# A change to a kernel

A Trainium2 kernel in Tile for eight cores. Each change is traced through the code before it is run; then its result is given, and at the end why.

## The reference

~~~python
import numpy as np
import jax
import jax.numpy as jnp
def _softmax(x, axis=-1):
    return jax.nn.softmax(x, axis=axis)
def _gelu(x):
    return jax.nn.gelu(x, approximate=True)
def _silu(x):
    return jax.nn.silu(x)
def _sigmoid(x):
    return jax.nn.sigmoid(x)
def _layernorm(x, axis=-1, eps=1e-05):
    m = jnp.mean(x, axis=axis, keepdims=True)
    v = jnp.var(x, axis=axis, keepdims=True)
    return (x - m) / jnp.sqrt(v + eps)
def _scatter_add(tgt, idx, src, axis=0):
    return tgt.at[idx].add(src)
def _segment_sum(src, seg, n):
    return jax.ops.segment_sum(src, seg, n)
kernel_name = 'mk_rec_standalone_d1_rec_r8_a6d737'
def setup_float32(seed: int=0):
    np.random.seed(seed)
    _w = jnp.asarray
    def _rec_inputs():
        import jax
        import jax.numpy as jnp
        _rk = jax.random.key(0)
        r_x = -0.000112629 + 1.00026 * jax.random.normal(jax.random.fold_in(_rk, 1), (1024, 50, 300), jnp.float32)
        r_label_embedding = -1.64977e-06 + 0.999867 * jax.random.normal(jax.random.fold_in(_rk, 2), (1024, 200, 300), jnp.float32)
        return (r_x, r_label_embedding)
    r_x, r_label_embedding = _rec_inputs()
    def _L0_rec_setup():
        import jax, jax.numpy as jnp
        import numpy as np
        E, U, C, T, N, B, K = (300, 300, 4, 8, 50, 512, 200)
        P = E * (E - 1) // 2
        PAD = jnp.float32(-2 ** 32 + 1)
        def _attn_pool(x, mask, w_a, b_a, w_b):
            score = jnp.exp((x @ w_a + b_a) @ w_b)
            score = jnp.where(mask == 0, PAD, score)
            p = jax.nn.softmax(score, axis=1)
            return jnp.einsum('bne,bn->be', x, p[..., 0])
        key = jax.random.key(0)
        ks = jax.random.split(key, 20)
        s = 0.02
        return {'x': jax.random.normal(ks[0], (B, N, E), jnp.float32), 'label_embedding': jax.random.normal(ks[1], (B, K, U), jnp.float32), 'w1': jax.random.normal(ks[2], (E, T), jnp.float32) * s, 'b1': jnp.zeros((T,), jnp.float32), 'w2': jax.random.normal(ks[3], (T, 1), jnp.float32) * s, 'w3': jax.random.normal(ks[4], (E, T), jnp.float32) * s, 'b3': jnp.zeros((T,), jnp.float32), 'w4': jax.random.normal(ks[5], (T, 1), jnp.float32) * s, 'w5': jax.random.normal(ks[6], (2 * E, E), jnp.float32) * s, 'b5': jnp.zeros((E,), jnp.float32), 'w6': jax.random.normal(ks[7], (E, E), jnp.float32) * s, 'b6': jnp.zeros((E,), jnp.float32), 'w7': jax.random.normal(ks[8], (P, E), jnp.float32) * s, 'b7': jnp.zeros((E,), jnp.float32), 'w8': jax.random.normal(ks[9], (2 * E, U), jnp.float32) * s, 'b8': jnp.zeros((U,), jnp.float32), 'v': jax.random.uniform(ks[10], (E, C), jnp.float32)}
    _L0_rec_all = _L0_rec_setup()
    _L0_rec_in = {k: v for k, v in _L0_rec_all.items() if k in ('w1', 'b1', 'w2', 'w3', 'b3', 'w4', 'w5', 'b5', 'w6', 'b6', 'w7', 'b7', 'w8', 'b8', 'v')}
    del _L0_rec_all
    return {'r_x': r_x, 'r_label_embedding': r_label_embedding, 'L0_rec_w1': _L0_rec_in['w1'], 'L0_rec_b1': _L0_rec_in['b1'], 'L0_rec_w2': _L0_rec_in['w2'], 'L0_rec_w3': _L0_rec_in['w3'], 'L0_rec_b3': _L0_rec_in['b3'], 'L0_rec_w4': _L0_rec_in['w4'], 'L0_rec_w5': _L0_rec_in['w5'], 'L0_rec_b5': _L0_rec_in['b5'], 'L0_rec_w6': _L0_rec_in['w6'], 'L0_rec_b6': _L0_rec_in['b6'], 'L0_rec_w7': _L0_rec_in['w7'], 'L0_rec_b7': _L0_rec_in['b7'], 'L0_rec_w8': _L0_rec_in['w8'], 'L0_rec_b8': _L0_rec_in['b8'], 'L0_rec_v': _L0_rec_in['v']}
def reference_float32(r_x, r_label_embedding, L0_rec_w1, L0_rec_b1, L0_rec_w2, L0_rec_w3, L0_rec_b3, L0_rec_w4, L0_rec_w5, L0_rec_b5, L0_rec_w6, L0_rec_b6, L0_rec_w7, L0_rec_b7, L0_rec_w8, L0_rec_b8, L0_rec_v):
    import jax
    import jax.numpy as jnp
    def _L0_rec_ref(x, label_embedding, w1, b1, w2, w3, b3, w4, w5, b5, w6, b6, w7, b7, w8, b8, v):
        import jax, jax.numpy as jnp
        import numpy as np
        E, U, C, T, N, B, K = (300, 300, 4, 8, 50, 512, 200)
        P = E * (E - 1) // 2
        PAD = jnp.float32(-2 ** 32 + 1)
        def _attn_pool(x, mask, w_a, b_a, w_b):
            score = jnp.exp((x @ w_a + b_a) @ w_b)
            score = jnp.where(mask == 0, PAD, score)
            p = jax.nn.softmax(score, axis=1)
            return jnp.einsum('bne,bn->be', x, p[..., 0])
        mask = jnp.sign(jnp.sum(jnp.abs(x), axis=2))[..., None]
        q1 = _attn_pool(x, mask, w1, b1, w2)
        q2 = _attn_pool(x, mask, w3, b3, w4)
        h = jnp.concatenate([q1, q2], axis=1) @ w5 + b5
        f6 = h @ w6 + b6
        iu, ju = jnp.triu_indices(E, k=1)
        g = (v @ v.T)[iu, ju]
        cross = h[:, iu] * h[:, ju] * g
        f7 = cross @ w7 + b7
        out8 = jnp.concatenate([f6, f7], axis=1) @ w8 + b8
        return jnp.einsum('bu,bku->bk', out8, label_embedding)
    y = _L0_rec_ref(r_x, r_label_embedding, L0_rec_w1, L0_rec_b1, L0_rec_w2, L0_rec_w3, L0_rec_b3, L0_rec_w4, L0_rec_w5, L0_rec_b5, L0_rec_w6, L0_rec_b6, L0_rec_w7, L0_rec_b7, L0_rec_w8, L0_rec_b8, L0_rec_v)
    return y
_drawn_inputs = setup_float32
def setup_float32(seed=0):
    import zlib
    import numpy as np
    out = dict(_drawn_inputs(seed))
    spreads = {'L0_rec_b1': (0.0, 0.8),
     'L0_rec_b3': (0.0, 0.8),
     'L0_rec_b5': (0.0, 0.1),
     'L0_rec_b6': (0.0, 0.1),
     'L0_rec_b7': (0.0, 0.1),
     'L0_rec_b8': (0.0, 0.1)}
    factors = {'L0_rec_w1': 8.0, 'L0_rec_w2': 8.0, 'L0_rec_w3': 8.0, 'L0_rec_w4': 8.0}
    for name, (base, spread) in spreads.items():
        noise = np.random.default_rng([zlib.crc32(name.encode()), seed]).standard_normal(out[name].shape)
        drawn = base * np.exp(spread * noise) if base else spread * noise
        out[name] = jnp.asarray(drawn.astype(out[name].dtype))
    for name, factor in factors.items():
        out[name] = (out[name] * factor).astype(out[name].dtype)
    return out
def setup_inputs():
    return {k: jnp.asarray(v).astype(jnp.bfloat16) for k, v in setup_float32(0).items()}
def reference(**inputs):
    out = reference_float32(**{k: v.astype(jnp.float32) for k, v in inputs.items()})
    return jax.tree.map(lambda v: v.astype(jnp.bfloat16), out)
~~~

## The kernel

This version passes the check below.

~~~python
import numpy as np
import ml_dtypes
import concourse.bass as bass
from concourse import mybir
from concourse.masks import make_identity
dt = mybir.dt
BF = dt.bfloat16
F32 = dt.float32
OP = mybir.AluOpType
AF = mybir.ActivationFunctionType
AX = mybir.AxisListType
S8 = ("core_a", "core_b", "hbm")
GROUPS = [list(range(8))]
E = 300
T, R = 6, 8
PAD = -4294967295.0
SPLIT = [(4, 12)] * 7 + [(5, 5)]
PIECES = ((0, 4), (4, 7), (7, 8))
def input_shard_spec():
    return {"r_x": (S8, None, None), "r_label_embedding": (S8, None, None)}
def _tables():
    blocks = []
    for jb in range(38):
        lo, hi = 1 + R * jb, min(R * jb + R, 299)
        j0 = min(lo, 292)
        for ib in range(50):
            i0 = T * ib
            if i0 >= hi:
                continue
            blocks.append((i0, j0, lo, hi))
    assert len(blocks) <= 1024
    idx = np.zeros((8, 128, 4 + T), np.int32)
    msk = np.zeros((8, 128, T, R), np.float32)
    for n in range(1024):
        c, p = n % 8, n // 8
        i0, j0, lo, hi = blocks[n] if n < len(blocks) else (0, 1, 1, 0)
        idx[c, p, 0], idx[c, p, 1], idx[c, p, 8], idx[c, p, 9] = i0, j0, E + i0, E + j0
        for a in range(T):
            i = i0 + a
            idx[c, p, 2 + a] = i * (599 - i) // 2 + j0 - i - 1
            for t in range(R):
                j = j0 + t
                if lo <= j <= hi and i < j:
                    msk[c, p, a, t] = 1.0
    assert idx.min() >= 0 and idx[:, :, 2:8].max() + R <= 44850
    return idx, msk
def kernel(tc, ins, outs):
    nc = tc.nc
    x, lab, w7 = ins["r_x"], ins["r_label_embedding"], ins["L0_rec_w7"]
    W = {k: ins["L0_rec_" + k] for k in ("w1", "b1", "w2", "w3", "b3", "w4", "w5", "b5", "w6", "b6", "b7", "w8", "b8", "v")}
    idx_np, msk_np = _tables()
    idx_d = nc.inline_tensor(idx_np, name="pair_idx")
    msk_d = nc.inline_tensor(msk_np, name="pair_msk")
    cst = np.zeros((128, 128 + 128), np.float32)
    for p in range(128):
        cst[p, (p % 16) * 8:(p % 16) * 8 + 8] = 1.0
        cst[p, 128 + (p % 8) * 16 + p // 8] = 1.0
    cst_d = nc.inline_tensor(cst.astype(ml_dtypes.bfloat16), name="sel_cst")
    bm_np = np.zeros((100, 2), np.float32)
    bm_np[:50, 0] = 1.0
    bm_np[50:, 1] = 1.0
    bm_d = nc.inline_tensor(bm_np, name="half_msk")
    hdr = [nc.dram_tensor(f"h_all{q}", [2, E, 256], BF) for q in range(2)]
    with (
        tc.sbuf_pool(name="const", bufs=1) as cp,
        tc.sbuf_pool(name="work", bufs=2) as wk,
        tc.psum_pool(name="ps", bufs=1) as pp,
    ):
        mine = [cp.tile([16, hi - lo, 200], BF, name=f"mine{lo}") for lo, hi in PIECES]
        every = [nc.dram_tensor(f"res_all{lo}", [8, hi - lo, 16, 200], BF) for lo, hi in PIECES]
        frs = [cp.tile([128, E], BF, name=f"fr{s}") for s in range(8)]
        with (
            tc.collective(
                replica_groups=GROUPS,
                shared_outs=[h[:, :, :] for h in hdr] + [f[:] for f in frs] + [e[:, :, :, :] for e in every],
                sems=10 + len(PIECES),
            ) as cc,
        ):
            _body(tc, nc, cc, cp, wk, pp, x, lab, w7, W, idx_d, msk_d, cst_d, bm_d, hdr, mine, every, frs, outs)
def _body(tc, nc, cc, cp, wk, pp, x, lab, w7, W, idx_d, msk_d, cst_d, bm_d, hdr, mine, every, frs, outs):
    V, A, G, P, SP = nc.vector, nc.scalar, nc.gpsimd, nc.tensor, nc.sync
    big = lambda nm: wk.tile([128, 25, E], BF, name=nm, tag="big", bufs=4)
    def psum(shape, dtype, nm, tag="mm", bufs=3):
        return pp.tile(shape, dtype, name=nm, tag=tag, bufs=bufs)
    xq = []
    def load_x(q, parts):
        xt = big(f"xt{q}")[0:100, 0:16, :]
        for lo, hi in parts:
            d = SP.dma_start(out=xt[:, lo:hi, :], in_=x[32 * q + 2 * lo:32 * q + 2 * hi].rearrange("(g t) n e -> (t n) g e", t=2))
        xq.append(xt)
        return d
    w13 = cp.tile([100, 2, 3, 8], BF, name="w13")
    w24 = cp.tile([8, 2], BF, name="w24")
    b13 = cp.tile([8, 2], BF, name="b13")
    it = cp.tile([128, 4 + T], dt.int32, name="it")
    with nc.allow_non_contiguous_dma(reason="small weights"):
        for h, (a, b) in enumerate((("w1", "w2"), ("w3", "w4"))):
            A.dma_start(out=w13[:, h], in_=W[a][:, :].rearrange("(c p) t -> p c t", p=100))
        A.dma_start(out=w24[:, 0:1], in_=W["w2"][:, :])
        load_x(0, ((0, 8), (8, 16)))
        SP.dma_start(out=w24[:, 1:2], in_=W["w4"][:, :])
        load_x(1, ((0, 16),))
        pid = G.partition_id()
        G.dma_start(out=it[:], in_=idx_d[bass.ds(pid, 1), :, :].rearrange("a p n -> (a p) n"))
        for h in range(2):
            G.dma_start(out=b13[:, h:h + 1], in_=W["b1" if h == 0 else "b3"][:].rearrange("(t o) -> t o", o=1))
    w5 = cp.tile([100, 6 * E + 28], BF, name="w5")
    SP.dma_start(out=w5[:, 0:6 * E].rearrange("p (c e) -> p c e", c=6), in_=W["w5"][:, :].rearrange("(c p) e -> p c e", p=100))
    load_x(2, ((0, 16),))
    load_x(3, ((0, 16),))
    bm = cp.tile([100, 2], F32, name="bm")
    SP.dma_start(out=bm[:], in_=bm_d[:, :])
    br = cp.tile([9, 100], BF, name="br")
    for k, b in enumerate(("b5", "b6", "b7")):
        SP.dma_start(out=br[3 * k:3 * k + 3, :], in_=W[b][:].rearrange("(c e) -> c e", c=3))
    mk = cp.tile([128, T, R], F32, name="mk")
    pid2 = SP.partition_id()
    SP.dma_start(out=mk[:], in_=msk_d[bass.ds(pid2, 1), :, :, :].rearrange("a p n m -> (a p) n m"))
    cs = cp.tile([128, 256], BF, name="cs")
    SP.dma_start(out=cs[:], in_=cst_d[:, :])
    b8 = cp.tile([1, E], BF, name="b8")
    SP.dma_start(out=b8[:], in_=W["b8"][:].rearrange("(o e) -> o e", o=1))
    w6 = cp.tile([100, 3, E], BF, name="w6")
    SP.dma_start(out=w6[:], in_=W["w6"][:, :].rearrange("(c p) e -> p c e", p=100))
    w8 = cp.tile([100, 6, E], BF, name="w8")
    SP.dma_start(out=w8[:], in_=W["w8"][:, :].rearrange("(c p) e -> p c e", p=100))
    sel = cs[:, 0:128]
    gat = cs[:, 128:256].rearrange("p (g b) -> p g b", g=8)
    lts = []
    st = {}
    def load_label(s_, gate):
        lt = big(f"lt{s_}")
        for lo, hi in ((0, 13), (13, 25)):
            d = SP.dma_start(out=lt[:, lo:hi, :], in_=lab[16 * s_:16 * (s_ + 1), :, :].rearrange("b (g k) u -> (b g) k u", g=8)[:, lo:hi, :])
            if lo == 0:
                tc.add_manual_dep(d.ins, gate.ins.name, mybir.DependencyInfo(mybir.DependencyClass.Sync, mybir.DependencyReason.DATA), reason="keep the DMA queues short for the exchanges")
        lts.append(lt)
    with tc.manual_schedule():
        warm = cp.tile([128, 512], BF, name="warm")
        V.memset(warm[:], 0.0)
        ones = cp.tile([1, 128], BF, name="ones")
        V.memset(ones[:], 1.0)
        ident = cp.tile([128, 128], BF, name="ident")
        make_identity(nc, ident[:])
        idf = cp.tile([100, 100], F32, name="idf")
        make_identity(nc, idf[:])
        V.memset(w5[:, 6 * E:], 0.0)
        xTs = [cp.tile([100, 828], BF, name=f"xT{k}") for k in range(6)]
        for xT in xTs:
            V.memset(xT[:, 800:], 0.0)
        tl = cp.tile([1, 8], F32, name="tl")
        A.activation(tl[:], ones[0:1, 0:8], AF.Exp)
        pw_ = psum([128, 512], F32, "pwarm", "acc", 2)
        def busy(n):
            for _ in range(n):
                P.matmul(pw_[:], lhsT=warm[:, 0:128], rhs=warm[:], start=True, stop=True)
        busy(9)
        pbds = [cp.tile([100, 4, 288], BF, name=f"pbd{q}") for q in range(2)]
        for q in range(2):
            G.memset(pbds[q][:], 0.0)
        vi = cp.tile([128, T * 4], BF, name="vi")
        vj = cp.tile([128, R * 4], BF, name="vj")
        off = lambda k: bass.IndirectOffsetOnAxis(ap=it[:, k:k + 1], axis=0)
        G.indirect_dma_start(out=vi[:], out_offset=None, in_=W["v"][:, :], in_offset=off(0))
        G.indirect_dma_start(out=vj[:], out_offset=None, in_=W["v"][:, :], in_offset=off(1))
        wt = [cp.tile([128, R, E], BF, name=f"wt{a}") for a in range(T)]
        def load_w7(a):
            st["w7", a] = G.indirect_dma_start(out=wt[a][:].rearrange("p r e -> p (r e)"), out_offset=None, in_=w7[:, :], in_offset=off(2 + a))
        for a in range(5):
            load_w7(a)
        gp = cp.tile([128, T, R, 4], F32, name="gp")
        vj4 = vj[:].rearrange("p (r c) -> p r c", c=4)
        for a in range(T):
            G.tensor_tensor(out=gp[:, a], in0=vj4, in1=vi[:, None, a * 4:(a + 1) * 4].to_broadcast([128, R, 4]), op=OP.mult)
        sela = cp.tile([128, 128, 8], BF, name="sela")
        G.tensor_copy(sela[:], ident[:, :, None].to_broadcast([128, 128, 8]))
        gg = cp.tile([128, T, R], F32, name="gg")
        def pair_g():
            V.tensor_reduce(out=gg[:], in_=gp[:], axis=AX.X, op=OP.add)
            V.tensor_tensor(out=gg[:], in0=gg[:], in1=mk[:], op=OP.mult)
        todo = {0: [], 1: [], 2: []}
        for a_ in range(T):
            for t_ in range(R):
                todo[2 if t_ == 6 else 1 if t_ == 4 else 0].append((a_, t_))
        def scale(eng, n):
            for _ in range(min(n, len(todo[eng]))):
                a, t = todo[eng].pop(0)
                o, sc = wt[a][:, t, :], gg[:, a, t:t + 1]
                if eng == 2:
                    G.tensor_scalar(o, o, sc, None, op0=OP.mult)
                elif eng == 1:
                    A.activation(o, o, AF.Copy, scale=sc)
                else:
                    V.tensor_scalar(o, o, sc, None, op0=OP.mult)
        wab = cp.tile([100, 3, 2, 2], BF, name="wab")
        bz = cp.tile([64, 1], F32, name="bz")
        bT = cp.tile([100, 9], F32, name="bT")
        def score_weights():
            pm = psum([128, 512], F32, "pm")
            wT = cp.tile([8, 2, E], BF, name="wT")
            for h in range(2):
                pw = psum([8, 3, 100], BF, "pw")
                for c in range(3):
                    P.transpose(pw[:, c, :], w13[:, h, c, :], ident[0:100, 0:100])
                V.tensor_copy(wT[:, h, :].rearrange("t (c e) -> t c e", c=3), pw[:])
            for h in range(2):
                for c in range(3):
                    P.matmul(pm[0:100, h * 3 + c:h * 3 + c + 1], lhsT=wT[:, h, c * 100:(c + 1) * 100], rhs=w24[:, h:h + 1], start=True, stop=True)
            pmv = pm[0:100, 0:6].rearrange("p (h c) -> p c h", c=3)
            V.tensor_copy(wab[:, :, :, 0], pmv)
            V.tensor_tensor(out=wab[:, :, :, 1], in0=pmv, in1=wab[:, :, :, 0], op=OP.subtract)
        def score_bias():
            b13x = cp.tile([8, 2, 2, 32], BF, name="b13x")
            V.memset(b13x[:], 0.0)
            for h in range(2):
                V.tensor_copy(b13x[:, h, h, :], b13[:, h:h + 1].to_broadcast([8, 32]))
            pm = psum([64, 1], F32, "pmb")
            for h in range(2):
                P.matmul(pm[:], lhsT=b13x[:, h].rearrange("t a b -> t (a b)"), rhs=w24[:, h:h + 1], start=(h == 0), stop=(h == 1))
            V.tensor_copy(bz[:], pm[:])
        def bias_T():
            pbt = psum([100, 9], BF, "pbt")
            P.transpose(pbt[:], br[:], ident[0:9, 0:9])
            V.tensor_copy(bT[:], pbt[:])
        def tr(u):
            q, hf = u // 2, u % 2
            for c in range(3):
                pt = psum([100, 8, 100], BF, "pt", "res", 1) if c == 2 else psum([100, 8, 100], BF, "pt", "tp", 2)
                if c == 2:
                    busy(1)
                for g in range(8):
                    P.transpose(pt[:, g, :], xq[q][:, 8 * hf + g, c * 100:(c + 1) * 100], ident[0:100, 0:100])
                xT = xTs[3 * hf + c][:, 0:800].rearrange("p (g m) -> p g m", g=8)
                if c == 1 and hf == 0:
                    V.tensor_copy(xT, pt[:])
                else:
                    A.copy(xT, pt[:])
        def score(u):
            if u % 4 == 0:
                st["sc", u // 4] = psum([128, 32, 2, 2], F32, "sc")
            sc = st["sc", u // 4]
            for g in range(8):
                for c in range(3):
                    P.matmul(sc[:, 8 * (u % 4) + g], lhsT=xTs[3 * (u % 2) + c][:, g * 100:g * 100 + 128], rhs=wab[:, c].rearrange("p h l -> p (h l)"), start=(c == 0), stop=(c == 2))
        def mask_ops(q):
            xu = xq[q].bitcast(dt.uint16)
            if q % 2 == 0:
                st["am", q // 2] = wk.tile([100, 32], F32, name="am")
                st["zz", q // 2] = wk.tile([100, 2, 2, 32], F32, name="zz")
            am, zz = st["am", q // 2], st["zz", q // 2]
            mm = wk.tile([100, 16, 284], dt.uint16, name="mm", tag="prod")
            flat = mm[:].rearrange("p g n -> p (g n)")
            m1, m2, m3, m4 = [flat[:, 16 * o:16 * (o + n)].rearrange("p (g n) -> p g n", g=16) for o, n in ((0, 150), (150, 76), (226, 38), (264, 20))]
            V.tensor_tensor(out=m1, in0=xu[:, :, 0:150], in1=xu[:, :, 150:300], op=OP.bitwise_or)
            yield
            V.tensor_tensor(out=m2, in0=m1[:, :, 0:76], in1=m1[:, :, 74:150], op=OP.bitwise_or)
            yield
            V.tensor_tensor(out=m3, in0=m2[:, :, 0:38], in1=m2[:, :, 38:76], op=OP.bitwise_or)
            yield
            V.tensor_tensor(out=m4, in0=m3[:, :, 0:20], in1=m3[:, :, 18:38], op=OP.bitwise_or)
            yield
            V.tensor_scalar(m4, m4, 0x7FFF, None, op0=OP.bitwise_and)
            yield
            V.tensor_reduce(out=am[:, 16 * (q % 2):16 * (q % 2) + 16], in_=m4, axis=AX.X, op=OP.max)
            yield
            if q % 2 == 1:
                V.tensor_scalar(zz[:, 1], am[:, None, :].to_broadcast([100, 2, 32]), 0.0, PAD, op0=OP.is_equal, op1=OP.mult)
            yield
        def step(gen, n=1):
            for _ in range(n):
                next(gen, None)
        def zsum(q):
            V.tensor_reduce(out=st["zz", q][:, 0].rearrange("p h g -> p g h"), in_=st["sc", q][0:100], axis=AX.X, op=OP.add)
        def z0(q):
            zz = st["zz", q]
            zt = psum([64, 2, 100], F32, "zt")
            for k in range(2):
                P.transpose(zt[:, k, :], zz[:, k].rearrange("p h g -> p (h g)"), idf[:])
            s = wk.tile([64, 100], F32, name="s")
            A.activation(s[:], zt[:, 0, :], AF.Exp, bias=bz[:])
            st["s", q] = s, zt
        def z1(q):
            s, zt = st["s", q]
            s2 = wk.tile([64, 2, 50], F32, name="s2")
            nm = wk.tile([64, 2], F32, name="nm")
            for t in range(2):
                V.tensor_tensor_reduce(out=s2[:, t], in0=zt[:, 1, 50 * t:50 * t + 50], in1=s[:, 50 * t:50 * t + 50], scale=-1.0, scalar=3.0e38, op0=OP.add, op1=OP.min, accum_out=nm[:, t:t + 1])
            pe = wk.tile([64, 2, 50], F32, name="pe")
            sm = wk.tile([64, 2], F32, name="sm")
            for t in range(2):
                A.activation(pe[:, t, :], s2[:, t], AF.Exp, scale=-1.0, bias=nm[:, t:t + 1], accum_out=sm[:, t:t + 1])
            st["pe", q] = pe, sm
        def z2(q):
            pe, sm = st["pe", q]
            rs = wk.tile([64, 2], F32, name="rs")
            V.reciprocal(rs[:], sm[:])
            pb = wk.tile([64, 2, 50], BF, name="pb")
            V.tensor_tensor(out=pb[:], in0=pe[:], in1=rs[:, :, None].to_broadcast([64, 2, 50]), op=OP.mult)
            st["pb", q] = pb
        def z3(q):
            pb = st["pb", q]
            ptr = psum([100, 2, 32], BF, "ptr")
            P.transpose(ptr[:].rearrange("p h g -> p (h g)"), pb[:].rearrange("p t n -> p (t n)"), ident[0:64, 0:64])
            pv = pbds[q][:].rearrange("p j (i x) -> p j i x", x=36)
            for t in range(2):
                V.tensor_scalar(pv[:, :, :, 2 * t:2 * t + 2], ptr[:].rearrange("p h (j i) -> p j i h", j=4), bm[:, t:t + 1], None, op0=OP.mult)
        def pool_q(q):
            pq = psum([128, E], F32, "pq", "acc", 2)
            for i in range(8):
                for j in range(4):
                    g = 8 * j + i
                    P.matmul(pq[32 * j:32 * j + 32, :], lhsT=pbds[q][:, j, 32 * i:32 * i + 32], rhs=xq[2 * q + g // 16][:, g % 16, :], start=(i == 0), stop=(i == 7), tile_position=(0, 32 * j), skip_group_check=True)
            qs = wk.tile([128, E], BF, name="qs")
            A.copy(qs[:], pq[:])
            st["qs", q] = qs
        def q_tr(q):
            qs = st["qs", q]
            pt = psum([100, 3, 128], BF, "qt")
            for c in range(3):
                P.transpose(pt[:, c, :], qs[:, c * 100:(c + 1) * 100], ident[:])
            qT = wk.tile([100, 2, 3, 64], BF, name="qT")
            pv = pt[:].rearrange("p c (b h) -> p h c b", h=2)
            V.tensor_copy(qT[:, 0], pv[:, 0])
            A.copy(qT[:, 1], pv[:, 1])
            st["qT", q] = qT
        hT = cp.tile([100, 3, 128], BF, name="hT")
        def dense_h(q):
            qT = st["qT", q]
            ph = psum([128, 3, 64], F32, "ph")
            for c in range(3):
                for k in range(6):
                    P.matmul(ph[:, c, :], lhsT=w5[:, k * E + c * 100:k * E + c * 100 + 128], rhs=qT[:, k // 3, k % 3, :], start=(k == 0), stop=(k == 5))
            hq = wk.tile([100, 2, 3, 32], BF, name="hq")
            V.tensor_tensor(out=hq[:].rearrange("p f c b -> p c f b"), in0=ph[0:100].rearrange("p c (f b) -> p c f b", f=2), in1=bT[:, 0:3, None, None].to_broadcast([100, 3, 2, 32]), op=OP.add)
            inc = cc.remote_dma_broadcast_einops(hdr[q][:, :, :].rearrange("f (c p) (r b) -> f c p r b", c=3, r=8), hq[:], remote_sem=cc.sems[q], repeat="R p f c b -> S f c p R b")
            cc.wait_inc(cc.sems[q], inc, acquire=[hdr[q][:, :, :]])
            A.copy(hT[:, :, 64 * q:64 * (q + 1)].rearrange("p c (f b) -> p f c b", f=2), hq[:])
        hab = {}
        def expand(k):
            src = hdr[k // 2][:, :, :].rearrange("f e n -> (f e) n")
            ha = cp.tile([128, T, 256], BF, name=f"ha{k}")
            hb = cp.tile([128, R, 256], BF, name=f"hb{k}")
            o = (8, 9) if k % 2 else (0, 1)
            st["ha", k] = G.indirect_dma_start(out=ha[:].rearrange("p t b -> p (t b)"), out_offset=None, in_=src, in_offset=off(o[0]))
            G.indirect_dma_start(out=hb[:].rearrange("p t b -> p (t b)"), out_offset=None, in_=src, in_offset=off(o[1]))
            hab[k] = ha, hb
        xas = {}
        def make_xa(s_, a):
            q, hf = s_ // 2, s_ % 2
            ha, hb = hab[q]
            xa = wk.tile([128, R, 128], BF, name="xa", bufs=8)
            bv = hb[:].rearrange("p t (r f b) -> p t r f b", r=8, f=2)[:, :, :, hf, :]
            av = ha[:].rearrange("p t (r f b) -> p t r f b", r=8, f=2)[:, :, :, hf, :]
            V.tensor_tensor(out=xa[:].rearrange("p t (r b) -> p t r b", r=8), in0=bv, in1=av[:, a:a + 1].to_broadcast([128, R, 8, 16]), op=OP.mult)
            xas[s_, a] = xa
        ms = [mask_ops(q) for q in range(4)]
        tr(0)
        tr(1)
        busy(1)
        score_weights()
        step(ms[0], 7)
        busy(2)
        score(0)
        busy(1)
        tr(2)
        step(ms[1], 2)
        score(1)
        busy(1)
        tr(3)
        step(ms[1], 5)
        score(2)
        busy(1)
        tr(4)
        step(ms[2], 1)
        score(3)
        zsum(0)
        busy(1)
        tr(5)
        score_bias()
        z0(0)
        step(ms[2], 1)
        z1(0)
        step(ms[2], 2)
        score(4)
        z2(0)
        busy(1)
        tr(6)
        step(ms[2], 3)
        bias_T()
        z3(0)
        score(5)
        busy(1)
        pool_q(0)
        step(ms[3], 1)
        busy(2)
        q_tr(0)
        step(ms[3], 1)
        busy(2)
        dense_h(0)
        expand(0)
        load_w7(5)
        expand(1)
        tr(7)
        step(ms[3], 5)
        pair_g()
        score(6)
        busy(1)
        score(7)
        scale(0, 4)
        zsum(1)
        busy(2)
        z0(1)
        scale(0, 3)
        z1(1)
        scale(0, 4)
        scale(1, 1)
        z2(1)
        busy(8)
        z3(1)
        scale(0, 6)
        scale(1, 2)
        busy(2)
        pool_q(1)
        scale(2, 4)
        busy(3)
        q_tr(1)
        scale(0, 6)
        scale(1, 1)
        busy(2)
        dense_h(1)
        make_xa(0, 0)
        make_xa(0, 1)
        scale(0, 3)
        make_xa(0, 2)
        scale(0, 4)
        make_xa(0, 3)
        scale(0, 6)
        scale(2, 2)
        scale(1, 2)
        expand(2)
        expand(3)
        def cross_mm(s_, a):
            if a == 0:
                st["pf", s_] = psum([128, E], F32, "pf", "acc", 2)
            for t in range(R):
                P.matmul(st["pf", s_][:], lhsT=xas[s_, a][:, t, :], rhs=wt[a][:, t, :], start=(a == 0 and t == 0), stop=(a == T - 1 and t == R - 1))
        def send_f(s_):
            fs = wk.tile([128, E], BF, name="fs")
            A.copy(fs[:], st["pf", s_][:])
            sem = cc.sems[2 + s_]
            inc = cc.remote_dma_broadcast_einops(frs[s_][:], fs[:], remote_sem=sem, rearrange="R (S b) e -> S (R b) e")
            cc.wait_inc(sem, inc, acquire=[frs[s_][:]])
        base = cp.tile([128, E], BF, name="base")
        def make_base():
            f6 = cp.tile([100, 3, 128], BF, name="f6")
            pf6 = psum([100, 3, 128], F32, "pf6")
            for c in range(3):
                for k in range(3):
                    P.matmul(pf6[:, c, :], lhsT=w6[:, k, c * 100:(c + 1) * 100], rhs=hT[:, k, :], start=(k == 0), stop=(k == 2))
            V.tensor_tensor(out=f6[:], in0=pf6[:], in1=bT[:, 3:6, None].to_broadcast([100, 3, 128]), op=OP.add)
            bTb = cp.tile([100, 3], BF, name="bTb")
            V.tensor_copy(bTb[:], bT[:, 6:9])
            pbo = psum([1, E], F32, "pbo")
            for c in range(3):
                P.matmul(pbo[:], lhsT=bTb[:, c:c + 1], rhs=w8[:, 3 + c, :], start=(c == 0), stop=(c == 2))
            bo = cp.tile([1, E], BF, name="bo")
            V.tensor_tensor(out=bo[:], in0=pbo[:], in1=b8[:], op=OP.add)
            st["base"] = f6, bo
        def make_base2():
            f6, bo = st["base"]
            pb = psum([128, E], F32, "pbase")
            for c in range(3):
                P.matmul(pb[:], lhsT=f6[:, c, :], rhs=w8[:, c, :], start=(c == 0), stop=False)
            P.matmul(pb[:], lhsT=ones[:], rhs=bo[:], start=False, stop=True)
            A.copy(base[:], pb[:])
        def out8_a(s_):
            pT = psum([100, 3, 128], F32, "pT")
            for c in range(3):
                P.matmul(pT[:, c, :], lhsT=frs[s_][:, c * 100:(c + 1) * 100], rhs=sel, start=True, stop=True)
            f7 = wk.tile([100, 3, 128], BF, name="f7")
            st["f7i", s_] = A.copy(f7[:], pT[:])
            st["f7", s_] = f7
        def out8_b(s_):
            f7 = st["f7", s_]
            po = psum([128, E], F32, "po")
            P.matmul(po[:], lhsT=sela[:, 16 * s_:16 * s_ + 16, :].rearrange("p b g -> p (b g)"), rhs=base[:], start=True, stop=False)
            for c in range(3):
                P.matmul(po[:], lhsT=f7[:, c, :], rhs=w8[:, 3 + c, :], start=False, stop=(c == 2))
            ob = wk.tile([128, E], BF, name="ob")
            A.copy(ob[:], po[:])
            st["ob", s_] = ob
            st["rr", s_] = wk.tile([128, 25], F32, name="rr", bufs=4)
            st["prod", s_] = wk.tile([128, 16, E], BF, name="prod", tag="prod")
        def lab_pool(s_):
            lt, ob, prod = lts[s_], st["ob", s_], st["prod", s_]
            NA, NP = SPLIT[s_]
            for k in range(NA, NA + NP, 2):
                n = min(2, NA + NP - k)
                G.tensor_tensor(out=prod[:, k:k + n, :], in0=lt[:, k:k + n, :], in1=ob[:, None, :].to_broadcast([128, n, E]), op=OP.mult)
        def lab_mul(s_):
            lt, ob, prod = lts[s_], st["ob", s_], st["prod", s_]
            NA = SPLIT[s_][0]
            V.tensor_tensor(out=prod[:, 0:NA, :], in0=lt[:, 0:NA, :], in1=ob[:, None, :].to_broadcast([128, NA, E]), op=OP.mult)
        def lab_ttr(s_, lo, hi):
            lt, ob, rr = lts[s_], st["ob", s_], st["rr", s_]
            for k in range(25 - hi, 25 - lo):
                junk = wk.tile([128, E], BF, name="junk")
                V.tensor_tensor_reduce(out=junk[:], in0=lt[:, k, :], in1=ob[:], scale=1.0, scalar=0.0, op0=OP.mult, op1=OP.add, accum_out=rr[:, k:k + 1])
        def lab_acc(s_, lo, hi):
            prod, rr = st["prod", s_], st["rr", s_]
            for k in range(lo, hi):
                junk2 = wk.tile([128, E], BF, name="junk2")
                A.activation(junk2[:], prod[:, k, :], AF.Copy, accum_out=rr[:, k:k + 1])
        def finish_lab(s_):
            rb = wk.tile([128, 25], BF, name="rb")
            V.tensor_copy(rb[:], st["rr", s_][:])
            pres = psum([16, 200], F32, "pres", "res", 1)
            for g in range(8):
                P.matmul(pres[:, g * 25:(g + 1) * 25], lhsT=gat[:, g, :], rhs=rb[:], start=True, stop=True)
            for i, (lo, hi) in enumerate(PIECES):
                if lo <= s_ < hi:
                    A.copy(mine[i][:, s_ - lo, :], pres[:])
                if s_ == hi - 1:
                    sem = cc.sems[10 + i]
                    inc = cc.remote_dma_broadcast_einops(every[i][:, :, :, :], mine[i][:], remote_sem=sem, repeat="R p s f -> S R s p f")
                    cc.wait_inc(sem, inc, acquire=[every[i][:, :, :, :]])
                    SP.dma_start(out=outs[0][:, :].rearrange("(r s p) k -> r s (p k)", p=16, s=8)[:, lo:hi, :], in_=every[i][:, :, :, :].rearrange("r s p k -> r s (p k)"))
        make_xa(0, 4)
        make_xa(0, 5)
        load_label(0, st["ha", 0])
        load_label(1, st["ha", 2])
        for s_ in range(8):
            nx = s_ + 1 < 8
            for a in range(T):
                cross_mm(s_, a)
                if a == 0:
                    if s_ >= 3:
                        finish_lab(s_ - 3)
                    if s_ >= 2:
                        lab_ttr(s_ - 2, 6, 9)
                        lab_acc(s_ - 2, 4, 10)
                if nx and a < 4:
                    for k in ((0, 1), (2,), (3,), (4,))[a]:
                        make_xa(s_ + 1, k)
                if a == 3 and s_ == 0:
                    make_base()
                if a == 5 and s_ == 0:
                    make_base2()
                if a == 2 and s_ >= 1:
                    out8_a(s_ - 1)
                    if s_ + 1 < 8:
                        load_label(s_ + 1, st["f7i", s_ - 1])
                    if s_ >= 2:
                        lab_acc(s_ - 2, 10, 13)
                if a == 3 and s_ >= 1:
                    out8_b(s_ - 1)
                    if s_ >= 2:
                        lab_acc(s_ - 2, 13, 16)
                    lab_mul(s_ - 1)
                    lab_pool(s_ - 1)
                    lab_ttr(s_ - 1, 0, 1)
                if a == 4 and nx:
                    make_xa(s_ + 1, 5)
                if a == 4 and s_ >= 1:
                    lab_ttr(s_ - 1, 1, 6)
                    lab_acc(s_ - 1, 0, 4)
            send_f(s_)
        finish_lab(5)
        lab_ttr(6, 6, 9)
        lab_acc(6, 4, 8)
        out8_a(7)
        lab_acc(6, 8, 10)
        out8_b(7)
        lab_mul(7)
        lab_pool(7)
        lab_ttr(7, 0, 15)
        lab_acc(6, 10, 16)
        finish_lab(6)
        lab_acc(7, 0, 10)
        finish_lab(7)
~~~

## The check

Each version is built for the chip and then run in the instruction-level simulator with its race detector on. The run must end, and the outputs must be finite and agree with the reference within bounds. A version can fail by a data race, a semaphore race, a deadlock, NaN or inf, wrong values, a read of memory that it has not written, or a refusal by the build. The simulator fills memory that was never written with NaN and refuses most reads of bytes that still belong to an earlier tile. Tile gives a tile its slot at its first write; tiles of one tag take their slots in the order in which the code first writes them, while other ready work may be reordered; a deadlock over slots is found when the kernel is built.

## Change 1, to the kernel above

~~~diff
--- before.py
+++ after.py
@@ -14,7 +14,7 @@
 E = 300
 T, R = 6, 8
 PAD = -4294967295.0
-SPLIT = [(4, 12)] * 7 + [(5, 5)]
+SPLIT = [(4, 12)] * 5 + [(4, 10), (5, 6), (6, 6)]
 PIECES = ((0, 4), (4, 7), (7, 8))
 def input_shard_spec():
     return {"r_x": (S8, None, None), "r_label_embedding": (S8, None, None)}
@@ -120,12 +120,14 @@
     SP.dma_start(out=cs[:], in_=cst_d[:, :])
     b8 = cp.tile([1, E], BF, name="b8")
     SP.dma_start(out=b8[:], in_=W["b8"][:].rearrange("(o e) -> o e", o=1))
-    w6 = cp.tile([100, 3, E], BF, name="w6")
-    SP.dma_start(out=w6[:], in_=W["w6"][:, :].rearrange("(c p) e -> p c e", p=100))
-    w8 = cp.tile([100, 6, E], BF, name="w8")
-    SP.dma_start(out=w8[:], in_=W["w8"][:, :].rearrange("(c p) e -> p c e", p=100))
     sel = cs[:, 0:128]
     gat = cs[:, 128:256].rearrange("p (g b) -> p g b", g=8)
+    w6 = cp.tile([100, 3, E], BF, name="w6")
+    w8 = cp.tile([100, 6, E], BF, name="w8")
+    def load_late():
+        d = SP.dma_start(out=w6[:], in_=W["w6"][:, :].rearrange("(c p) e -> p c e", p=100))
+        tc.add_manual_dep(d.ins, st["ha", 0].ins.name, mybir.DependencyInfo(mybir.DependencyClass.Sync, mybir.DependencyReason.DATA), reason="keep the DMA queues short for the exchanges")
+        SP.dma_start(out=w8[:], in_=W["w8"][:, :].rearrange("(c p) e -> p c e", p=100))
     lts = []
     st = {}
     def load_label(s_, gate):
@@ -166,7 +168,7 @@
         wt = [cp.tile([128, R, E], BF, name=f"wt{a}") for a in range(T)]
         def load_w7(a):
             st["w7", a] = G.indirect_dma_start(out=wt[a][:].rearrange("p r e -> p (r e)"), out_offset=None, in_=w7[:, :], in_offset=off(2 + a))
-        for a in range(5):
+        for a in range(3):
             load_w7(a)
         gp = cp.tile([128, T, R, 4], F32, name="gp")
         vj4 = vj[:].rearrange("p (r c) -> p r c", c=4)
@@ -181,7 +183,7 @@
         todo = {0: [], 1: [], 2: []}
         for a_ in range(T):
             for t_ in range(R):
-                todo[2 if t_ == 6 else 1 if t_ == 4 else 0].append((a_, t_))
+                todo[2 if t_ == 6 else 1 if t_ in (3, 4) else 0].append((a_, t_))
         def scale(eng, n):
             for _ in range(min(n, len(todo[eng]))):
                 a, t = todo[eng].pop(0)
@@ -225,7 +227,7 @@
         def tr(u):
             q, hf = u // 2, u % 2
             for c in range(3):
-                pt = psum([100, 8, 100], BF, "pt", "res", 1) if c == 2 else psum([100, 8, 100], BF, "pt", "tp", 2)
+                pt = psum([100, 8, 100], BF, "pt", *(("tp", 2), ("res", 1), ("tp", 2), ("acc", 2))[(3 * u + c) % 4])
                 if c == 2:
                     busy(1)
                 for g in range(8):
@@ -251,8 +253,9 @@
             mm = wk.tile([100, 16, 284], dt.uint16, name="mm", tag="prod")
             flat = mm[:].rearrange("p g n -> p (g n)")
             m1, m2, m3, m4 = [flat[:, 16 * o:16 * (o + n)].rearrange("p (g n) -> p g n", g=16) for o, n in ((0, 150), (150, 76), (226, 38), (264, 20))]
-            V.tensor_tensor(out=m1, in0=xu[:, :, 0:150], in1=xu[:, :, 150:300], op=OP.bitwise_or)
-            yield
+            for g in (slice(0, 8), slice(8, 16)):
+                V.tensor_tensor(out=m1[:, g], in0=xu[:, g, 0:150], in1=xu[:, g, 150:300], op=OP.bitwise_or)
+                yield
             V.tensor_tensor(out=m2, in0=m1[:, :, 0:76], in1=m1[:, :, 74:150], op=OP.bitwise_or)
             yield
             V.tensor_tensor(out=m3, in0=m2[:, :, 0:38], in1=m2[:, :, 38:76], op=OP.bitwise_or)
@@ -355,27 +358,29 @@
             xas[s_, a] = xa
         ms = [mask_ops(q) for q in range(4)]
         tr(0)
+        step(ms[0], 1)
         tr(1)
-        busy(1)
         score_weights()
-        step(ms[0], 7)
         busy(2)
         score(0)
         busy(1)
+        step(ms[0], 1)
         tr(2)
-        step(ms[1], 2)
+        step(ms[0], 2)
         score(1)
         busy(1)
         tr(3)
-        step(ms[1], 5)
+        step(ms[0], 4)
         score(2)
         busy(1)
+        step(ms[1], 1)
         tr(4)
-        step(ms[2], 1)
+        step(ms[1], 3)
         score(3)
+        busy(1)
+        tr(5)
+        step(ms[1], 4)
         zsum(0)
-        busy(1)
-        tr(5)
         score_bias()
         z0(0)
         step(ms[2], 1)
@@ -385,60 +390,36 @@
         z2(0)
         busy(1)
         tr(6)
-        step(ms[2], 3)
+        step(ms[2], 2)
         bias_T()
         z3(0)
+        pool_q(0)
+        step(ms[2], 1)
         score(5)
         busy(1)
-        pool_q(0)
-        step(ms[3], 1)
-        busy(2)
         q_tr(0)
-        step(ms[3], 1)
+        step(ms[2], 2)
         busy(2)
         dense_h(0)
         expand(0)
-        load_w7(5)
+        for a in range(3, T):
+            load_w7(a)
         expand(1)
         tr(7)
-        step(ms[3], 5)
         pair_g()
+        step(ms[3], 8)
         score(6)
         busy(1)
         score(7)
-        scale(0, 4)
         zsum(1)
+        scale(0, 5)
         busy(2)
         z0(1)
-        scale(0, 3)
         z1(1)
-        scale(0, 4)
-        scale(1, 1)
-        z2(1)
-        busy(8)
-        z3(1)
-        scale(0, 6)
-        scale(1, 2)
-        busy(2)
-        pool_q(1)
-        scale(2, 4)
-        busy(3)
-        q_tr(1)
-        scale(0, 6)
-        scale(1, 1)
-        busy(2)
-        dense_h(1)
-        make_xa(0, 0)
-        make_xa(0, 1)
-        scale(0, 3)
-        make_xa(0, 2)
-        scale(0, 4)
-        make_xa(0, 3)
-        scale(0, 6)
-        scale(2, 2)
-        scale(1, 2)
-        expand(2)
-        expand(3)
+        scale(0, 10)
+        scale(1, 6)
+        scale(2, 3)
+        busy(10)
         def cross_mm(s_, a):
             if a == 0:
                 st["pf", s_] = psum([128, E], F32, "pf", "acc", 2)
@@ -503,12 +484,12 @@
             V.tensor_tensor(out=prod[:, 0:NA, :], in0=lt[:, 0:NA, :], in1=ob[:, None, :].to_broadcast([128, NA, E]), op=OP.mult)
         def lab_ttr(s_, lo, hi):
             lt, ob, rr = lts[s_], st["ob", s_], st["rr", s_]
-            for k in range(25 - hi, 25 - lo):
+            for k in range(max(25 - hi, sum(SPLIT[s_])), 25 - lo):
                 junk = wk.tile([128, E], BF, name="junk")
                 V.tensor_tensor_reduce(out=junk[:], in0=lt[:, k, :], in1=ob[:], scale=1.0, scalar=0.0, op0=OP.mult, op1=OP.add, accum_out=rr[:, k:k + 1])
         def lab_acc(s_, lo, hi):
             prod, rr = st["prod", s_], st["rr", s_]
-            for k in range(lo, hi):
+            for k in range(lo, min(hi, sum(SPLIT[s_]))):
                 junk2 = wk.tile([128, E], BF, name="junk2")
                 A.activation(junk2[:], prod[:, k, :], AF.Copy, accum_out=rr[:, k:k + 1])
         def finish_lab(s_):
@@ -525,26 +506,62 @@
                     inc = cc.remote_dma_broadcast_einops(every[i][:, :, :, :], mine[i][:], remote_sem=sem, repeat="R p s f -> S R s p f")
                     cc.wait_inc(sem, inc, acquire=[every[i][:, :, :, :]])
                     SP.dma_start(out=outs[0][:, :].rearrange("(r s p) k -> r s (p k)", p=16, s=8)[:, lo:hi, :], in_=every[i][:, :, :, :].rearrange("r s p k -> r s (p k)"))
-        make_xa(0, 4)
-        make_xa(0, 5)
-        load_label(0, st["ha", 0])
-        load_label(1, st["ha", 2])
+        def at_0():
+            make_xa(0, 0)
+            make_xa(0, 1)
+        def at_00():
+            z2(1)
+            z3(1)
+            make_xa(0, 2)
+        def at_01():
+            pool_q(1)
+            scale(0, 5)
+            scale(1, 2)
+            make_xa(0, 3)
+        def at_02():
+            q_tr(1)
+            scale(0, 5)
+            scale(1, 2)
+            make_xa(0, 4)
+        def at_03():
+            dense_h(1)
+            scale(0, 5)
+            scale(1, 2)
+            scale(2, 3)
+            make_xa(0, 5)
+            expand(2)
+            expand(3)
+            load_late()
+            load_label(0, st["w7", 4])
+            load_label(1, st["ha", 2])
+        at_0()
+        hooks = {(0, 0): at_00, (0, 1): at_01, (0, 2): at_02, (0, 3): at_03}
         for s_ in range(8):
             nx = s_ + 1 < 8
             for a in range(T):
                 cross_mm(s_, a)
+                hooks.get((s_, a), lambda: None)()
                 if a == 0:
                     if s_ >= 3:
                         finish_lab(s_ - 3)
                     if s_ >= 2:
-                        lab_ttr(s_ - 2, 6, 9)
+                        lab_ttr(s_ - 2, 6, 25)
                         lab_acc(s_ - 2, 4, 10)
-                if nx and a < 4:
+                if nx and s_ == 0:
+                    if a == 4:
+                        make_xa(1, 0)
+                    if a == 5:
+                        for k in range(1, 4):
+                            make_xa(1, k)
+                elif s_ == 1 and a == 0:
+                    make_xa(1, 4)
+                    make_xa(1, 5)
+                if nx and a < 4 and s_ > 0:
                     for k in ((0, 1), (2,), (3,), (4,))[a]:
                         make_xa(s_ + 1, k)
-                if a == 3 and s_ == 0:
+                if a == 5 and s_ == 0:
                     make_base()
-                if a == 5 and s_ == 0:
+                if a == 1 and s_ == 1:
                     make_base2()
                 if a == 2 and s_ >= 1:
                     out8_a(s_ - 1)
@@ -559,22 +576,22 @@
                     lab_mul(s_ - 1)
                     lab_pool(s_ - 1)
                     lab_ttr(s_ - 1, 0, 1)
-                if a == 4 and nx:
+                if a == 4 and nx and s_ > 0:
                     make_xa(s_ + 1, 5)
                 if a == 4 and s_ >= 1:
-                    lab_ttr(s_ - 1, 1, 6)
+                    lab_ttr(s_ - 1, 1, 6 if nx else 10)
                     lab_acc(s_ - 1, 0, 4)
             send_f(s_)
         finish_lab(5)
-        lab_ttr(6, 6, 9)
+        lab_ttr(6, 10, 25)
         lab_acc(6, 4, 8)
         out8_a(7)
         lab_acc(6, 8, 10)
         out8_b(7)
         lab_mul(7)
         lab_pool(7)
-        lab_ttr(7, 0, 15)
+        lab_ttr(7, 0, 25)
         lab_acc(6, 10, 16)
         finish_lab(6)
-        lab_acc(7, 0, 10)
+        lab_acc(7, 0, 25)
         finish_lab(7)
~~~

### Trace

1. The hunks, in diff order.
 - `SPLIT`: slabs 5, 6, 7 become (4,10), (5,6), (6,6); this sets the `prod`/`rr` column ranges.
 - `w6`/`w8` loads move into `load_late`, gated on `st["ha", 0]`.
 - `load_w7` runs for a 0..2 early; 3..5 come after `expand(0)`.
 - `todo`: Scalar now takes t in (3, 4).
 - `tr`: PSUM tag cycles tp, res, tp, acc.
 - `mask_ops`: the first OR is split into two halves, one more yield.
 - Prologue: mask steps, scales, `pool_q`, `busy` reordered.
 - `z2(1)` to `dense_h(1)`, `expand(2)`, `expand(3)`, the last scales and `make_xa(0, 2..5)` move into hooks called inside the s_=0 loop.
 - `lab_ttr`/`lab_acc` are clamped by `sum(SPLIT[s_])`; their calls are widened.
 - `make_base`, `make_base2` and `make_xa(1, *)` come later.

2. `SPLIT` and `rr` coverage. Slab 0 (sum 16): acc ranges 0-4, 4-10, 10-13, 13-16 give 0..15; ttr(0,1) gives 24, (1,6) gives 19..23, (6,25) gives max(0,16)..18. Slab 5 (sum 14): acc 0..13, with (13,16) empty below 14 beyond column 13; ttr 24, 19..23, 14..18. Slab 6 (sum 11): acc 0..3, 4..7, 8..9, 10; ttr 24, then (1,10) gives 15..23, then (10,25) gives 11..14. Slab 7 (sum 12): acc 0..11, ttr 12..24. Products exist up to NA+NP each time. All 25 columns are written before each `finish_lab`.

3. `load_late`. Who writes `w6` and `w8` before the first read? at_03 calls `load_late()` at (0,3); `make_base()` runs at (0,5), `out8_b` later. `st["ha", 0]` is set by `expand(0)` long before. `load_label(0, st["w7", 4])` finds its key, set by `for a in range(3, T): load_w7(a)`, and `load_label(1, st["ha", 2])` follows `expand(2)` in the same hook. The `big` slots of xt0 and xt1 have had their last readers in the mask steps and `pool_q(0)`. Closed.

4. Mask generators. Yields are now two for m1, then m2, m3, m4, the AND, the reduce and zz: eight. ms[0]: 1+1+2+4 = 8. ms[1]: 1+3+4 = 8. ms[2]: 1+2+2+1+2 = 8. ms[3]: 8. The `zz` half for pair 0 is written by the last step of ms[1], ahead of `zsum(0)` and `z0(0)`; for pair 1 by ms[3], ahead of `z0(1)`. Closed.

5. `tr` and PSUM. Tags total mm 3 + acc 2 + tp 2 + res 1 = 8 banks, and a pt is 8·100·2 = 1600 bytes, inside a 2 KiB bank. `pwarm` holds one acc slot until `busy(10)`. Could an acc pt want that slot and wait on a later matmul? The pt tiles at (u,c) = (1,0), (2,1), (3,2), (5,0), (6,1), (7,2) come one at a time, each freed by its copy, and `pq(0)` falls between u=6 and u=7. One free slot suffices; allocation is from a free pool. In the loop `pf` 0 holds one slot and `pq(1)` the other, since `pwarm` is done; `pf` 1 follows `A.copy(qs[:], pq[:])`. No cycle.

6. `xTs` reuse. tr(2) follows score(0), tr(3) follows score(1), tr(4) follows score(2), tr(5) follows score(3), tr(6) follows score(4), tr(7) follows score(5). Each overwrite comes after its last reader. Closed.

7. `mm` tag, three slots. `sc` 0 lives from score(0) to zsum(0), while pt does not use this tag. `sc` 1 lives from score(4) to zsum(1) beside zt, pbt, ptr, qt, ph, each drained in turn. In the loop ptr, qt, ph, pf6, pbo, pbase, pT, po come one after another. Closed.

8. `xa`, eight slots. make_xa(0,0..5) uses six. (1,0) at (0,4) and (1,1) make eight; (1,2) and (1,3) at (0,5) reuse the slots of (0,0) and (0,1), whose matmuls were issued earlier. At (1,0): (1,4), (1,5), (2,0), (2,1) reuse (0,2)..(0,5). (2,2) at (1,1) reuses (1,0), read by cross_mm(1,0). Each xa is written before its own `cross_mm`: (0,2) in the hook of (0,0), and (0,5) in the hook of (0,3). Closed.

9. Exchanges. `dense_h(1)` at (0,3) is a send that needs no later instruction; `expand(2)` and `expand(3)` follow it. make_xa(2,·) uses hab[1], written by `expand(1)`; make_xa(4,·) at s_=3 uses hab[2]. `hT` is complete before `make_base` at (0,5), and `base` is written at (1,1), before `out8_b(0)` at (1,3). Closed.

10. Is each `wt[a]` fully scaled before `cross_mm(0, a)` reads it? The lists: todo[0] has t = 0, 1, 2, 5, 7, five per a, 30 entries; todo[1] has t = 3, 4, two per a, 12 entries; todo[2] has t = 6, one per a, 6 entries. Before the loop: scale(0,5) and scale(0,10) give a = 0..2; scale(1,6) gives a = 0..2; scale(2,3) gives (0,6), (1,6), (2,6). So cross_mm(0,0..2) read finished rows.

11. The middle trip. The loop body is `cross_mm(s_, a)` and then `hooks.get((s_, a), lambda: None)()`, so a hook runs after that a's matmuls. at_01 does scale(0,5) and scale(1,2) for a = 3, after cross_mm(0,1): in time. at_02 does a = 4, after cross_mm(0,2): in time. at_03 does a = 5 and also `scale(2, 3)`, which pops (3,6), (4,6), (5,6). It runs after cross_mm(0,3), whose t = 6 matmul reads `rhs=wt[a][:, t, :]` with a = 3. No earlier call has popped (3,6): todo[2] had exactly three pops. That row is therefore raw w7 at the read.

12. Does any mechanism save it? The dependency tracker sees the matmul read first and the GpSimd write second, so it orders the write after the read (WAR). This is no race; it fixes the wrong order on every schedule. Rows (4,6) and (5,6) precede cross_mm(0,4) and cross_mm(0,5), and slabs 1..7 read all rows scaled. The fault is confined to slab 0, row (3,6), on all cores.

13. Is the error large enough? The missing factor is `gg` = g·mask. For valid pairs g has mean 1 and variance 4·(1/9 − 1/16) ≈ 0.19, about 0.19·1000 ≈ 190 units over the blocks. About 32 near-diagonal blocks that should be masked add about 32. The block count: jb 0..35 give 900, and jb 36 and 37 give 50 each, so 1000, leaving 24 dummies. Each dummy is `(0, 1, 1, 0)` with zero mask and now adds the same term h3·h7·w7[897]: 24² = 576 coherent units. About 800 against 44850·1.19 ≈ 53500 gives roughly 12 % RMS error of f7 in slab 0. f7 dominates out8: about sqrt(44850)·0.02 times cross, against sqrt(300)·0.02 times h for f6. All values stay finite, since `wt[3]` is loaded.

14. Forecast. Coverage, slots, mask steps and late loads all close. The one fault met is the unscaled row (3,6) in cross_mm(0,3), certain on every schedule, spoiling the 16 slab-0 rows of each core by around a tenth, well beyond bf16 rounding. The bounds are not printed, so a loose bound is the only way through. Wrong values are expected.

Verdict before the run: it gives wrong values (chance of passing: 8 in 100).

### Result

The version gave wrong values.

~~~text
AssertionError: relative error 4.528549e-02 > 2e-2
assert 0.045285494649735254 < 0.02
~~~

## Trying a fix

Step 11 found it: `scale(2, 3)` in `at_03` scales row (3,6) only after `cross_mm(0, 3)` has read it. Step 13's roughly 12 % in one slab of eight gives about 0.12/sqrt(8) = 0.043 overall, which fits the message's 0.0453 against its bound of 0.02.

~~~diff
--- before.py
+++ after.py
@@ -523,4 +523,5 @@
             scale(0, 5)
             scale(1, 2)
+            scale(2, 3)
             make_xa(0, 4)
         def at_03():
@@ -528,5 +529,4 @@
             scale(0, 5)
             scale(1, 2)
-            scale(2, 3)
             make_xa(0, 5)
             expand(2)
~~~

The hook of (0,2) now pops (3,6), (4,6) and (5,6) before `cross_mm(0, 3)`, so every row is scaled before its first read. All three `wt` tiles are already loaded by `load_w7`, no tile or semaphore is added, and GpSimd runs the multiplies ahead of `dense_h(1)` and `expand(2)` without waiting on either. The remaining risk is an unseen second fault; the predicted size of the first leaves little room for one. Chance of passing: 93 in 100.

The patched version passed the check.

The pass confirms that the misplaced `scale(2, 3)` was the only fault the check sees; the patched version was not run on a chip. The patch cures it and keeps the change, including the hooks. It gives up a little of the deferral: (4,6) and (5,6) were already in time in `at_03`, and now come one matmul group earlier. Popping one more row in the prologue's `scale(2, 3)` would also cover (3,6).

## Why change 1 failed

The rule is the code's own program order: a matmul placed before an in-place scale reads the unscaled rows, and the tracker then orders the scale as a write after that read, so nothing is reported as a race. A chip would compute the same wrong sums. Before the change, all the scale calls stood ahead of the loop, so every row was finished before the first `cross_mm`.

The trace in hindsight. Step 11 decided it, by popping `todo[2]` by hand and placing the hook after `cross_mm`. One count in step 13 is off: row (3,6) is masked when i0 + 3 >= j0 + 6, which holds in 25 of the 1000 blocks, not about 32. The estimate stays at about 12 %, since the 24 dummies give most of the extra error. On the late loads of step 1: only the `w6` load carries the added dependency on `st["ha", 0]`, and the `w8` load follows it in the code on the same queue, inside `tc.manual_schedule()`, so it is held behind it. Step 14 left open that a loose bound might let it through, and the bound proved tight enough. The trace named no second fault, and the run of the patched version showed none.

To carry over. When in-place scaling of shared weights is moved from before a loop into hooks called after each matmul group, pop each engine's work list by hand and check that every row is scaled before the first matmul that reads it.
